# A change to a kernel

A Trainium2 kernel in raw Bass. Each change is traced through the code before it is run; then its result is given, and at the end why.

## The inputs

From the reference program:

~~~python
kernel_name = 'mk_audio_tower_d1_tok_aud1d768_r4_f2a7bf'
~~~

The reference program's inputs, by name, type and shape:

~~~text
x: float32 [16, 120000]
L0_tok_mel_filters: float32 [40, 51]
L0_tok_dct: float32 [13, 40]
L0_tok_w_proj: float32 [13, 192]
L0_tok_b_proj: float32 [192]
L0_attn_U_Q: float32 [96, 192]
L0_attn_V_Q: float32 [192, 96]
L0_attn_U_K: float32 [96, 192]
L0_attn_V_K: float32 [192, 96]
L0_attn_U_V: float32 [96, 192]
L0_attn_V_V: float32 [192, 96]
L0_attn_bias_q: float32 [192]
L0_attn_bias_k: float32 [192]
L0_attn_bias_v: float32 [192]
L0_attn_M_U: float32 [16, 64]
L0_attn_M_V: float32 [64, 16]
L0_ffn_gate_w: float32 [8, 192]
L0_ffn_gate_b: float32 [8]
L0_ffn_W1: float32 [8, 192, 192]
L0_ffn_B1: float32 [8, 192]
L0_ffn_W3: float32 [8, 192, 192]
L0_ffn_B3: float32 [8, 192]
L0_ffn_W2: float32 [8, 96, 192]
L0_ffn_B2: float32 [8, 192]
L0_ffn_Ws1: float32 [192, 192]
L0_ffn_Bs1: float32 [192]
L0_ffn_Ws3: float32 [192, 192]
L0_ffn_Bs3: float32 [192]
L0_ffn_Ws2: float32 [96, 192]
L0_ffn_Bs2: float32 [192]
~~~

## The kernel

This version passes the check below. Parts that the changes do not touch are left out, as marked.

~~~python
import concourse.bass as bass
from concourse import mybir
from contextlib import ExitStack
import itertools
B, T = 16, 120000
FRAME, STEP = 100, 160
NF = 1 + (T - FRAME) // STEP
BINS = FRAME // 2 + 1
NMEL, NMFCC = 40, 13
E, R, RM = 192, 96, 64
H, D = 12, 16
HG, G3 = 4, 3
TP, J = 125, 6
HC = 375
NX, I = 8, 96
NE1 = NX + 1
NFF = NE1 * I
CH = (NFF + 127) // 128
U = 2 * CH
ALPHA, LIMIT, EPS = 1.702, 7.0, 1e-5
XS = 1024.0
SLOTS = 6
QPARTS = ((0, 3, 0), (3, 2, 1), (5, 1, 2))
KPARTS = ((0, 3), (3, 2), (5, 1))
KROWS = SLOTS * D
MROWS = 3
TILES = HG * J
LEAD = TILES + 8
NPAIR = B * G3 * TILES
PV_COLS = ((0, 188), (188, 375), (375, 563), (563, 750))
PV_FROM = HG + 1
PV_LAST = range(len(PV_COLS) * (J - 1), len(PV_COLS) * J)
TURN_O = 3
MT_AT = 18
NPRE, NPREP = 9, 3
PRE_AFTER = {2: (0, 1), 6: (2,), 8: (3,), 10: (4,), 12: (5,), 15: (6,), 17: (7,), 19: (8,)}
PRE_RESTS = {k + 1: tiles[0] - 2 for k, tiles in PRE_AFTER.items() if 2 <= tiles[0] < 6}
PREP_AFTER = {12: (0, 1), 15: (2,)}
def schedule(prep=False, pre=None, a_tiles=TILES):
    tiles = []
    for k in range(TILES):
        tiles.append(("A", k) if k < a_tiles else ("M", k) if k == MT_AT and a_tiles > 15 else None)
        tiles.append(("B", k))
        if prep:
            tiles += [("F", i) for i in PREP_AFTER.get(k, ())]
        if pre is not None:
            tiles += [("P", i, pre) for i in PRE_AFTER.get(k, ())]
    assert len(tiles) % 3 == 0
    return tiles
def first_schedule():
    tiles = [("P", i, 0) for i in range(NPRE)]
    tiles += [("P", i, 1) for i in range(NPRE)]
    tiles += [("A", n - LEAD) for n in range(LEAD)] + [None]
    assert len(tiles) % 3 == 0
    return tiles
class Chain:
    def __init__(self, eng, sem, per):
        self.eng, self.sem, self.k, self.per, self.m = eng, sem, 0, per, 0
    def begin(self, m):
        self.m, self.k = m, 0
    def link(self, ins):
        self.k += 1
        ins.then_inc(self.sem, 1)
        self.eng.wait_ge(self.sem, self.per * self.m + self.k)
    def end(self):
        assert self.per == self.k, (self.per, self.k)
def build(nc, x, melT, dct, w_proj, b_proj, vqT, uqh, vkT, uk, vvT, uv, bqh, bk, bv, muT, mv, gwT, gb,
          w1, b1, w3, b3, w2, b2, dft, ident, tri4, tri8, sel, out):
    fp32, bf16, fp16, i32 = mybir.dt.float32, mybir.dt.bfloat16, mybir.dt.float16, mybir.dt.int32
    ALU, ACT, AX = mybir.AluOpType, mybir.ActivationFunctionType, mybir.AxisListType
    ctx = ExitStack()
    with ctx:
        def sb(name, shape, dt):
            return ctx.enter_context(nc.sbuf_tensor(name, shape, dt))
        def sem(name):
            return ctx.enter_context(nc.semaphore(name))
        h0_dram = nc.dram_tensor("h0_scratch", (B, TP, J * E), fp32, kind="Internal").ap()
        qk_dram = nc.dram_tensor("qk_scratch", (B, 2, 3, E, NF), bf16, kind="Internal").ap()
        v_dram = nc.dram_tensor("v_scratch", (B, TP, J * H * 32), fp32, kind="Internal").ap()
# ... lines 80 to 100 left out
        V = sb("V", [TP, G3, J, HG, 32], fp32)
        vtmp = sb("vtmp", [TP, J, H, 32], fp32)
        OT = sb("OT", [128, NF], fp32)
# ... lines 104 to 167 left out
        def tmp(rows, n):
            nonlocal o_
            o_ += n
            return scratch[0:rows, o_ - n:o_]
# ... lines 172 to 181 left out
        ps = ctx.enter_context(nc.psum_tensor("ps", [128, 8, 512], fp32))
        def slot(s, rows=128, n=HC):
            return ps[0:rows, 2 * s:2 * s + 2, 0:n]
# ... lines 185 to 200 left out
        a_done, max_done, b_done, exp_done, pv_done = sem("a_done"), sem("max_done"), sem("b_done"), sem("exp_done"), sem("pv_done")
# ... lines 202 to 206 left out
        comb_turned, combT_ready, comb_spread = sem("comb_turned"), sem("combT_ready"), sem("comb_spread")
        h1_done, h3_done, h1_copied, hh_ready = sem("h1_done"), sem("h3_done"), sem("h1_copied"), sem("hh_ready")
        xg_ready, tanh_ready, g_ready, w2_done = sem("xg_ready"), sem("tanh_ready"), sem("g_ready"), sem("w2_done")
# ... lines 210 to 212 left out
        def wait(eng, s, value):
            if not isinstance(value, int) or value > 0:
                eng.wait_ge(s, value)
        MUL, ADD, SUB, MAX, MIN = ALU.mult, ALU.add, ALU.subtract, ALU.max, ALU.min
# ... lines 217 to 246 left out
        PLAIN, FIRST = schedule(), first_schedule()
        SECTIONS = (schedule(prep=True), PLAIN, schedule(pre=2))
        LAST_A = NPAIR - LEAD - (NPAIR - 2 * TILES)
        def in_slot(tiles):
            return [(tile, p % 3) for p, tile in enumerate(tiles) if tile is not None]
        block = ctx.enter_context(nc.Block())
        @block.sync
        def _(sp):
            for dst, src in tok_loads:
                sp.dma_start(dst, src).then_inc(tok_loaded, 16)
            def load_frames(b, q):
                src = x[bass.ds(b, 1), :].rearrange("o (p j s) -> (o p) j s", p=TP, j=J)[:, :, 0:FRAME]
                sp.dma_start(frames[:, q], src).then_inc(fr_loaded[q], 16)
            def store_h0(b, q):
                sp.wait_ge(h0_copied, b + 1)
                dst = h0_dram[bass.ds(b, 1)].rearrange("o p e -> (o p) e")
                sp.dma_start(dst, h0t[:, q % 2, :]).then_inc(h0_stored[q % 2], 16)
# ... lines 264 to 280 left out
            def h0_row(m):
                return h0_dram[bass.ds(m, 1)].rearrange("o p (j e) -> (o p) j e", j=J)
            def load_hP(m):
                wait(sp, x_turned, 2 * m)
                sp.dma_start(hP, h0_row(m)).then_inc(hp_loaded, 16)
            def load_hA(m):
                wait(sp, hA_free, m)
                wait(sp, ln2_ready, m)
                sp.dma_start(hA, h0_row(m)).then_inc(ha_loaded, 16)
            def store_parts(m):
                sp.wait_ge(parts_ready, 4 * (m + 1))
                for t in range(4):
                    rows = 128 if t % 2 == 0 else E - 128
                    r0 = 128 * (t % 2)
                    dst = qk_dram[bass.ds(m, 1), t // 2, :, r0:r0 + rows, :].rearrange("o c f t -> (o f) c t")
                    sp.dma_start(dst, parts[0:rows, t]).then_inc(parts_stored, 16)
            def store_v(m):
                sp.wait_ge(v_ready, 3 * (m + 1))
                dst = v_dram[bass.ds(m, 1)].rearrange("o p c -> (o p) c")
                sp.dma_start(dst, vtmp[:].rearrange("p j h c -> p (j h c)")).then_inc(v_stored, 16)
            def load_stacks(m, g):
                free_at = None if isinstance(m, int) and m == 0 else sp.snap(72 * m + 24 * g - 48)
                used_at = None if isinstance(m, int) and m == 0 else sp.snap(18 * m + 6 * g - 12)
                if g == 0:
                    sp.wait_ge(parts_stored, 64 * (m + 1))
                if free_at is not None:
                    sp.wait_ge(b_done, free_at)
                h0 = g * HG * D
                for s0, n, part in QPARTS:
                    for s in range(s0, s0 + n):
                        src = qk_dram[bass.ds(m, 1), 0, part, h0:h0 + HG * D, :].rearrange("o (h d) t -> (o d) h t", h=HG)
                        sp.dma_start(qs[16 * s:16 * s + 16, g, :].rearrange("p (h t) -> p h t", h=HG), src).then_inc(stacks_loaded[g], 16)
                for s0, n in KPARTS:
                    for s in range(s0, s0 + n):
                        src = qk_dram[bass.ds(m, 1), 1, s - s0, h0:h0 + HG * D, :].rearrange("o (h d) t -> (o d) h t", h=HG)
                        sp.dma_start(ks[16 * s:16 * s + 16, g, :].rearrange("p (h t) -> p h t", h=HG), src).then_inc(stacks_loaded[g], 16)
                if g == 0:
                    sp.wait_ge(v_stored, 16 * (m + 1))
                if used_at is not None:
                    sp.wait_ge(pv_done, used_at)
                src = v_dram[bass.ds(m, 1)].rearrange("o p (j c) -> (o p) j c", j=J)[:, :, 128 * g:128 * g + 128]
                sp.dma_start(V[:, g].rearrange("p j h c -> p j (h c)"), src).then_inc(v_loaded[g], 16)
            def load_maxrows(m, g):
                sp.wait_ge(mT_ready, 3 * m + g + 1)
                for c in range(3):
                    dst = qs[KROWS + c:KROWS + c + 1, g, :].rearrange("o (r t) -> o r t", r=TILES)
                    sp.dma_start(dst, mTs[TILES * c:TILES * c + TILES, :]).then_inc(maxrows_loaded[g], 16)
            def store_y(m):
                for n in range(2):
                    sp.wait_ge(y_added, 2 * m + n + 1)
                    dst = out[bass.ds(m, 1)].rearrange("o (p j) e -> (o p) j e", j=J)[:, 3 * n:3 * n + 3, :]
                    sp.dma_start(dst, hB[:, 3 * n:3 * n + 3, :]).then_inc(y_stored, 16)
            def body(b, do_ffn=True, do_pre=True, more=True, nxt=True):
                if do_ffn:
                    load_hA(b)
                load_maxrows(b, 1)
                if nxt:
                    load_stacks(b + 1, 0)
                if do_ffn:
                    store_y(b - 1)
                load_maxrows(b, 2)
                if nxt:
                    load_stacks(b + 1, 1)
                if do_pre and more:
                    load_hP(b + 3)
                if nxt:
                    load_maxrows(b + 1, 0)
                if do_pre:
                    store_parts(b + 2)
                    store_v(b + 2)
                if nxt:
                    load_stacks(b + 1, 2)
            load_hP(1)
            load_hA(0)
            store_parts(0)
            sp.wait_ge(w_split, 4)
            store_v(0)
            for g in range(G3):
                load_stacks(0, g)
            load_hP(2)
            load_maxrows(0, 0)
            store_parts(1)
            store_v(1)
            body(0, do_ffn=False)
            with sp.Fori(1, B - 3) as b:
                body(b)
            body(B - 3, more=False)
            body(B - 2, do_pre=False)
            body(B - 1, do_pre=False, nxt=False)
            store_y(B - 1)
            sp.wait_ge(y_stored, 32 * B)
        @block.gpsimd
        def _(pool):
            def load_w(n):
                _, w, rem = wloads[n]
                for r in range(2):
                    src = w[128:E, :] if rem else w[64 * r:64 * r + 64, :]
                    pool.dma_start(wst[n % 2][64 * r:64 * r + 64, :], src).then_inc(w_loaded[n % 2], 16)
# ... lines 379 to 394 left out
            P_ = nc.gpsimd
            calls = itertools.count()
            def take_wait():
                k = 1 + next(calls) % 63
                P_.tensor_tensor(idle[:, k:k + 1], idle[:, 0:1], idle[:, 0:1], op=MUL)
            chr_, chw = Chain(pool, ch_route, ROUTE_OPS), Chain(pool, ch_ln1, 1)
            def add_attention(b, g):
                pool.wait_ge(norm_done, 3 * b + g + 1)
                if g == 0:
                    pool.wait_ge(ha_loaded, 16 * (b + 1))
                v = hA[:, :, 64 * g:64 * g + 64]
                P_.tensor_tensor(v, v, onrm[:].rearrange("p (j h) d -> p j (h d)", j=J), op=ADD).then_inc(h_added, 1)
            def ffn_norm(m):
                pool.wait_ge(var2_ready, m + 1)
                P_.tensor_tensor(rstd[:, 1, :], ve[:], neghalf[:], op=ALU.pow).then_inc(pow2_done, 1)
                pool.wait_ge(pow2_done, m + 1)
                P_.tensor_tensor(nmr[:], nmean[:], rstd[:, 1, :], op=MUL).then_inc(rstd2_ready, 1)
                wait(pool, y_stored, 32 * m)
                take_wait()
                P_.tensor_copy(hB, hA).then_inc(hA_free, 1)
            def pre_norm(m):
                pool.wait_ge(var1_ready, m + 1)
                chw.begin(m)
                chw.link(P_.tensor_tensor(rstd[:, 0, :], ve[:], neghalf[:], op=ALU.pow))
                chw.end()
                take_wait()
                for j in range(J):
                    ins = P_.tensor_scalar(hP[:, j, :], hP[:, j, :], mvr[:, j, 0:1], rstd[:, 0, j:j + 1], SUB, MUL)
                ins.then_inc(ln1_ready, 1)
            def third_parts(m):
                for t in range(4):
                    rows = 128 if t % 2 == 0 else E - 128
                    pool.wait_ge(part2_ready, 4 * m + t + 1)
                    P_.tensor_tensor(parts[0:rows, t, 2, :], rest[0:rows, t % 2, :], parts[0:rows, t, 1, :], op=SUB).then_inc(parts_ready, 1)
            def fold(dst, src, n):
                while n > 2:
                    n //= 2
                    chr_.link(P_.tensor_tensor(src[..., 0:n], src[..., 0:n], src[..., n:2 * n], op=ADD))
                chr_.link(P_.tensor_tensor(dst, src[..., 0:1], src[..., 1:2], op=ADD))
            def ranks(s, n, tri, dst):
                L = chr_.link
# ... lines 436 to 447 left out
            def route(m):
                L = chr_.link
# ... lines 450 to 485 left out
            for n in range(4, 8):
# ... lines 487 to 495 left out
                if n < 6:
                    pool.wait_ge(w_split, n - 3)
                    load_w(n + 2)
            def body(b, do_ffn=True, do_pre=True):
                if do_ffn:
                    add_attention(b - 1, 2)
                    ffn_norm(b - 1)
                    route(b - 1)
                add_attention(b, 0)
                if do_pre:
                    pre_norm(b + 2)
                add_attention(b, 1)
                if do_pre:
                    third_parts(b + 2)
            pre_norm(1)
            third_parts(0)
            third_parts(1)
            body(0, do_ffn=False)
            with pool.Fori(1, B - 2) as b:
                body(b)
# ... lines 516 to 521 left out
        def _(act):
            def halves(t):
                return t.rearrange("p (n c) -> p n c", n=2)
# ... lines 525 to 527 left out
            def square(b):
                act.wait_ge(dft_done, b + 1)
                if not isinstance(b, int):
                    act.wait_ge(mel_done, b)
                nc.scalar.activation(halves(power), slot(0, FRAME), ACT.Square).then_inc(power_ready, 1)
            def log(b):
                act.wait_ge(mel_done, b + 1)
                if not isinstance(b, int):
                    act.wait_ge(h0_done, b)
                nc.scalar.activation(halves(logm[0:NMEL, :]), slot(1, NMEL), ACT.Ln, bias=lneps[0:NMEL, :]).then_inc(log_ready, 1)
# ... lines 538 to 542 left out
            def pre_tile(m, i, s):
                if i < 2:
                    act.wait_ge(x_turned, 2 * m + i + 1)
                    if i == 0:
                        wait(act, proj_done, 7 * m)
                        nc.scalar.activation(halves(xA[:]), slot(s), ACT.Copy).then_inc(xA_ready, 1)
                    else:
                        nc.scalar.activation(halves(xB[0:65, :]), slot(s, 65), ACT.Copy).then_inc(xB_ready, 1)
                elif i < 6:
                    t = i - 2
                    rows = 128 if t % 2 == 0 else E - 128
                    act.wait_ge(proj_done, 7 * m + t + 1)
                    wait(act, parts_ready, 4 * m + t - 1)
                    nc.scalar.activation(halves(rest[0:rows, t % 2, :]), slot(s, rows), ACT.Copy).then_inc(raw_ready, 1)
                    if t == 0:
                        wait(act, parts_stored, 64 * m)
                    act.wait_ge(raw_ready, 4 * m + t + 1)
                    nc.scalar.activation(parts[0:rows, t, 0, :], rest[0:rows, t % 2, :], ACT.Copy).then_inc(part1_ready, 1)
                else:
                    q = i - 6
                    act.wait_ge(proj_done, 7 * m + q + 5)
                    if q == 0:
                        wait(act, v_stored, 16 * m)
                    src = ps[0:TP, 2 * s, 0:2 * E].rearrange("p (j h d) -> p j h d", j=2, h=H)
                    nc.scalar.activation(vtmp[:, 2 * q:2 * q + 2, :, 0:D], src, ACT.Copy).then_inc(v_ready, 1)
            def second_part(m, t):
                rows = 128 if t % 2 == 0 else E - 128
                act.wait_ge(rest_ready, 4 * m + t + 1)
                nc.scalar.activation(parts[0:rows, t, 1, :], rest[0:rows, t % 2, :], ACT.Copy).then_inc(part2_ready, 1)
            def prep_tile(m, i, s):
                act.wait_ge(x2_turned, 2 * m + i + 1)
                raw, hi = ((xA, x2Ah), (xB, x2B))[i]
                if i == 0:
                    wait(act, h3_done, U * m)
                nc.scalar.activation(halves(raw[:]), slot(s), ACT.Copy).then_inc(x2raw_ready, 1)
                act.wait_ge(x2raw_ready, 2 * m + i + 1)
                nc.scalar.activation(hi[:], raw[:], ACT.Copy).then_inc(x2hi_ready, 1)
            def ffn_apply(m, step):
                if step == 0:
                    act.wait_ge(rstd2_ready, m + 1)
                for j in range(3 * step, 3 * step + 3):
                    ins = nc.scalar.activation(hn2[:, j, 0:E], hA[:, j, :], ACT.Identity, bias=nmr[:, j:j + 1], scale=rstd[:, 1, j:j + 1])
                if step == 1:
                    ins.then_inc(ch_dup, 1)
                    act.wait_ge(ch_dup, m + 1)
                    nc.scalar.activation(hn2[:, :, E:256], hn2[:, :, 128:E], ACT.Copy).then_inc(ln2_ready, 1)
            def gate_exp(m):
                act.wait_ge(logits_ready, m + 1)
                nc.scalar.activation(sc[:], lg[:], ACT.Exp).then_inc(gexp_ready, 1)
            def copy_outputs(b, g):
                act.wait_ge(pv_done, 18 * b + 6 * g + 6)
                wait(act, o_turned, 3 * b + g)
                nc.scalar.activation(halves(OT[:]), slot(3), ACT.Copy).then_inc(o_copied, 1)
            def att(b, g, tiles, before=None, hold=False):
                for tile, s in in_slot(tiles):
                    k = tile[1]
                    if ("F", 0) in tiles and tile[0] == "B":
                        if k in (10, 11):
                            ffn_apply(b - 1, k - 10)
                        if k == 17:
                            gate_exp(b - 1)
                    if tile[0] == "P":
                        pre_tile(b + tile[2], k, s)
                        if 3 <= k < 7:
                            second_part(b + tile[2], k - 3)
                    if tile[0] == "F" and k < 2:
                        prep_tile(b - 1, k, s)
                    if tile[0] != "B":
                        continue
                    i, h = k // HG, k % HG
                    act.wait_ge(b_done, 72 * b + 24 * g + k + 1)
                    wait(act, pv_done, 18 * b + 6 * g + i - 1)
                    nc.scalar.activation(halves(probs[:, i % 2, h, :]), slot(s, TP), ACT.Exp).then_inc(exp_done, 1)
                    if k == 1 and before is not None:
                        copy_outputs(*before)
                if not hold:
                    copy_outputs(b, g)
            def ffn(m, outputs=None):
                for u in range(U):
                    c = u % CH
                    rows = min(128, NFF - 128 * c)
                    act.wait_ge(h1_done, U * m + u + 1)
                    if u >= 2:
                        act.wait_ge(hh_ready, U * m + u - 1)
                    for s in range(2):
                        ins = nc.scalar.activation(h1s[0:rows, u % 2, s, :], ps[0:rows, s, 0:HC], ACT.Identity,
                                                   bias=fb[0:rows, 2, s * CH + c:s * CH + c + 1], scale=wsc[0:rows, 8:9])
                    ins.then_inc(h1_copied, 1)
                    if u == 0 and outputs is not None:
                        copy_outputs(*outputs)
                    if u == 2:
                        act.wait_ge(comb_turned, m + 1)
                        wait(act, comb_spread, U * m)
                        nc.scalar.activation(halves(cTb[:]), slot(3, 4 * NE1), ACT.Copy)
                        wait(act, w2_done, U * m)
                        nc.scalar.activation(halves(cT[:]), slot(3, NE1), ACT.Copy).then_inc(combT_ready, 1)
                    act.wait_ge(xg_ready, U * m + u + 1)
                    nc.scalar.activation(th[0:rows, :], xg[0:rows, :], ACT.Tanh, scale=ALPHA / 2).then_inc(tanh_ready, 1)
            def body(b, sections=SECTIONS):
                first, last = isinstance(b, int) and b == 0, isinstance(b, int) and b == B - 1
                att(b, 0, sections[0], None if first else (b - 1, 2), hold=not first)
                if not first:
                    ffn(b - 1, (b, 0))
                att(b, 1, sections[1], hold=True)
                att(b, 2, sections[2], (b, 1), hold=not last)
            for tile, s in in_slot(FIRST):
                if tile[0] == "P":
                    pre_tile(tile[2], tile[1], s)
                    if 3 <= tile[1] < 7:
                        second_part(tile[2], tile[1] - 3)
            body(0, (PLAIN, PLAIN, SECTIONS[2]))
            with act.Fori(1, B - 2) as b:
                body(b)
            body(B - 2, (SECTIONS[0], PLAIN, PLAIN))
            body(B - 1, (SECTIONS[0], schedule(a_tiles=LAST_A), schedule(a_tiles=0)))
            for step in range(2):
                ffn_apply(B - 1, step)
            for i in range(2):
                prep_tile(B - 1, i, i)
            gate_exp(B - 1)
            ffn(B - 1)
        @block.vector
        def _(dve):
            V_ = nc.vector
            su = Chain(dve, ch_setup, 0)
# ... lines 668 to 670 left out
            def setup_copy(n, dst, rows, cols, scale=1.0):
                dve.wait_ge(setup_pe, n)
                V_.tensor_scalar(dst, ps[0:rows, 7, 0:cols], scale, None, MUL).then_inc(setup_copied, 1)
# ... lines 674 to 679 left out
            def largest(k):
                dve.wait_ge(w_loaded[k % 2], 32 * (k // 2 + 1))
                V_.tensor_reduce(wmx[:, 4 + k:5 + k], wst[k % 2], axis=AX.X, op=MAX, apply_absolute_value=True).then_inc(w_seen, 1)
            def largest_all():
                dve.wait_ge(w_seen, 4)
                dve.wait_ge(late_loaded, 16 * len(late_loads))
                V_.tensor_reduce(wmx[:, 0:1], wmx[:, 4:8], axis=AX.X, op=MAX)
                V_.tensor_reduce(wmx[:, 1:2], gstage, axis=AX.X, op=MAX, apply_absolute_value=True).then_inc(setup_amax, 1)
            def scales():
                dve.wait_ge(setup_pool, 3)
# ... lines 690 to 704 left out
            def copy_frames(b):
                dve.wait_ge(fr_turned, b + 1)
                wait(dve, dft_done, b)
                V_.tensor_copy(frT.rearrange("p (n c) -> p n c", n=2), slot(0, FRAME)).then_inc(frT_ready, 1)
            def copy_h0(b, q, stored):
                dve.wait_ge(h0_done, b + 1)
                if stored is not None:
                    dve.wait_ge(h0_stored[q], stored)
                V_.tensor_copy(h0t[:, q, :].rearrange("p (n c) -> p n c", n=3), ps[0:TP, 4:7, 0:2 * E]).then_inc(h0_copied, 1)
            chp, cha, chn, chf, chl = (Chain(dve, s, n) for s, n in (
                (ch_pre, 2), (ch_att, 3), (ch_norm, 1), (ch_ffn, 1 + 3 * U), (ch_ln2, 2)))
            def ln_stats(src, j0, n):
                for j in range(j0, j0 + n):
                    ins = V_.bn_stats(st[:, j, :], src[:, j, :])
                return ins
            def ln_var(ch, scale, var_ready):
                V_.memset(ve[:], 0.0)
                for j in range(J):
                    ins = V_.bn_aggr(mvr[:, j, :], st[:, j, :])
                ch.link(ins)
                V_.tensor_scalar(nmean[:], mvr[:, :, 0], -1.0, None, MUL)
                V_.tensor_scalar(ve[:], mvr[:, :, 1], EPS, scale, ADD, MUL).then_inc(var_ready, 1)
            def pre_norm(m, step):
                if step == 0:
                    chp.begin(m)
                    dve.wait_ge(hp_loaded, 16 * (m + 1))
                if step < 3:
                    ins = ln_stats(hP, 2 * step, 2)
                    if step == 2:
                        chp.link(ins)
                if step == 3:
                    ln_var(chp, 1.0, var1_ready)
                    chp.end()
# ... lines 738 to 759 left out
            def pre_rest(m, t):
                rows = 128 if t % 2 == 0 else E - 128
                r_ = rest[0:rows, t % 2, :]
                dve.wait_ge(part1_ready, 4 * m + t + 1)
                V_.tensor_tensor(r_, r_, parts[0:rows, t, 0, :], op=SUB).then_inc(rest_ready, 1)
            def amax(a, s, n):
                dve.wait_ge(a_done, a + 1)
                V_.tensor_reduce(negm[:, n:n + 1], slot(s, TP), axis=AX.XY, op=MAX, negate=True).then_inc(max_done, 1)
            def max_parts(G):
                cha.begin(G)
                dve.wait_ge(max_done, 24 * G + 24)
                wait(dve, max_turned, G)
                cha.link(V_.tensor_copy(mpart[:, 0, :], negm[:]))
                cha.link(V_.tensor_tensor(mres[:], negm[:], mpart[:, 0, :], op=SUB))
                cha.link(V_.tensor_copy(mpart[:, 1, :], mres[:]))
                V_.tensor_tensor(mpart[:, 2, :], mres[:], mpart[:, 1, :], op=SUB).then_inc(mparts_ready, 1)
                cha.end()
            def copy_mT(G, s, a, before):
                dve.wait_ge(max_turned, G + 1)
                if a is not None:
                    dve.wait_ge(a_done, a + 1)
                if before is not None:
                    dve.wait_ge(*before)
                V_.tensor_copy(mTs[:], ps[0:3 * TILES, 2 * s + 1, 384:384 + 63].bitcast(bf16)[:, 0:TP]).then_inc(mT_ready, 1)
            def norm(b, g, step):
                G = 3 * b + g
# ... lines 786 to 797 left out
            def ffn_norm(m, step):
                if step == 0:
                    chl.begin(m)
                    dve.wait_ge(h_added, 3 * m + 3)
                if step < 3:
                    ins = ln_stats(hA, 2 * step, 2)
                    if step == 2:
                        chl.link(ins)
                if step == 3:
                    dve.wait_ge(ln1_ready, min(m + 3, B) if isinstance(m, int) else m + 3)
                    ln_var(chl, XS ** -2, var2_ready)
                    chl.end()
            def ffn_low(m, i):
                dve.wait_ge(x2hi_ready, 2 * m + i + 1)
                if i == 0:
                    V_.tensor_tensor(x2Al[:], xA[:], x2Ah[:], op=SUB).then_inc(x2lo_ready, 1)
                else:
                    V_.tensor_tensor(x2B[64:128, :], xB[64:128, :], x2B[64:128, :], op=SUB).then_inc(x2lo_ready, 1)
            def ffn_logits(m, s):
                chf.begin(m)
                dve.wait_ge(gate_done, m + 1)
                V_.tensor_scalar(lg[:], ps[0:TP, 2 * s, 0:J * NX].rearrange("p (j e) -> p j e", j=J), wsc[0:TP, 7:8], None,
                                 MUL).then_inc(gate_read, 1)
                dve.wait_ge(gate_read, m + 1)
                chf.link(V_.tensor_reduce(rj[:, 0, :], lg[:], axis=AX.X, op=MAX))
                V_.tensor_tensor(lg[:], lg[:], rj[:, 0, :, None].broadcast_to([TP, J, NX]), op=SUB).then_inc(logits_ready, 1)
            def att(b, g, tiles, pre=False):
                before = None if (isinstance(b, int) and b == 0 and g == 0) else (b, g - 1) if g > 0 else (b - 1, 2)
                for tile, s in in_slot(tiles):
                    kind, k = tile[0], tile[1]
                    if k == MT_AT and kind in "AM":
                        copy_mT(3 * b + g + 1, s, 72 * b + 24 * g + k + LEAD if kind == "A" else None,
                                (maxrows_loaded[g], 48 * (b + 1)))
                    if kind == "A":
                        amax(72 * b + 24 * g + k + LEAD, s, (k + LEAD) % TILES)
                        if k == 15:
                            max_parts(3 * b + g + 1)
                    if kind == "F" and k == 2:
                        ffn_logits(b - 1, s)
                    if kind == "B":
                        if before is not None and k == 4:
                            norm(*before, 0)
                            norm(*before, 1)
                        if ("F", 0) in tiles:
                            if 5 <= k < 9:
                                ffn_norm(b - 1, k - 5)
                            if k in (13, 14):
                                ffn_low(b - 1, k - 13)
                        if pre and 6 <= k < 10:
                            pre_norm(b + 2, k - 6)
                        t = PRE_RESTS.get(k)
                        if ("P", 0, 2) in tiles and t is not None:
                            pre_rest(b + 2, t)
            def swiglu(m, u):
                c = u % CH
                rows = min(128, NFF - 128 * c)
                dve.wait_ge(h3_done, U * m + u + 1)
                dve.wait_ge(h1_copied, U * m + u + 1)
                for s in range(2):
                    ins = V_.scalar_tensor_tensor(hh[0:rows, s, :], ps[0:rows, 2 + s, 0:HC], fb[0:rows, 3, s * CH + c:s * CH + c + 1],
                                                  h1s[0:rows, u % 2, s, :], op0=ADD, op1=MUL)
                ins.then_inc(hh_ready, 1)
                dve.wait_ge(hh_ready, U * m + u + 1)
                V_.tensor_scalar(xg[0:rows, :], hh[0:rows, 0, :], LIMIT, None, MIN).then_inc(xg_ready, 1)
                chf.link(V_.tensor_scalar(xl[0:rows, :], hh[0:rows, 1, :], LIMIT, -LIMIT, MIN, MAX))
            def gate_product(m, u):
                c = u % CH
                rows = min(128, NFF - 128 * c)
                dve.wait_ge(xg_ready, U * m + u + 1)
                dve.wait_ge(tanh_ready, U * m + u + 1)
                chf.link(V_.scalar_tensor_tensor(ga[0:rows, :], th[0:rows, :], 1.0, xg[0:rows, :], op0=ADD, op1=MUL))
                chf.link(V_.scalar_tensor_tensor(gt[0:rows, u % 2, :], xl[0:rows, :], 1.0, ga[0:rows, :], op0=ADD, op1=MUL))
            def weigh(m, u):
                c = u % CH
                rows = min(128, NFF - 128 * c)
                dve.wait_ge(comb_spread, U * m + u + 1)
                if u >= 3:
                    dve.wait_ge(w2_done, U * m + u - 2)
                V_.tensor_tensor(gg[0:rows, u % 3, :], ps[0:rows, 4, 0:HC], gt[0:rows, u % 2, :], op=MUL).then_inc(g_ready, 1)
            def add_y(m, n):
                dve.wait_ge(w2_done, U * m + CH * (n + 1))
                dve.wait_ge(hA_free, m + 1)
                v = hB[:, 3 * n:3 * n + 3, :]
                V_.tensor_tensor(v, ps[0:TP, 5:8, 0:E], v, op=ADD).then_inc(y_added, 1)
            def ffn(m):
                for u in range(U):
                    if u == CH + 3:
                        add_y(m, 0)
                    swiglu(m, u)
                    if u >= 2:
                        weigh(m, u - 2)
                    gate_product(m, u)
                weigh(m, U - 2)
                weigh(m, U - 1)
                add_y(m, 1)
                chf.end()
            def body(b, sections=SECTIONS):
                att(b, 0, sections[0])
                if not (isinstance(b, int) and b == 0):
                    ffn(b - 1)
                att(b, 1, sections[1], pre=("P", 0, 2) in sections[2])
                att(b, 2, sections[2])
            for tile, s in in_slot(FIRST):
                kind, k = tile[0], tile[1]
                if kind == "A":
                    n = k + LEAD
                    if n == TILES + 2:
                        copy_mT(0, s, n, None)
                    amax(n, s, n % TILES)
                    if n == TILES - 1:
                        max_parts(0)
                if kind == "P" and 3 <= k < 7:
                    pre_rest(tile[2], k - 3)
                if kind == "P" and k == 2 and tile[2] == 0:
                    for step in range(4):
                        pre_norm(1, step)
            body(0, (PLAIN, PLAIN, SECTIONS[2]))
            with dve.Fori(1, B - 2) as b:
                body(b)
            body(B - 2, (SECTIONS[0], PLAIN, PLAIN))
            body(B - 1, (SECTIONS[0], schedule(a_tiles=LAST_A), schedule(a_tiles=0)))
            for step in range(2):
                norm(B - 1, 2, step)
            for step in range(4):
                ffn_norm(B - 1, step)
            ffn_low(B - 1, 0)
            ffn_low(B - 1, 1)
            ffn_logits(B - 1, 2)
            ffn(B - 1)
        @block.tensor
        def _(pe):
            def mm(o, l, r, start=True, stop=True):
                return nc.tensor.matmul(o, l, r, start=start, stop=stop)
            def b7(rows, c0, c1):
                return ps[0:rows, 7, c0:c1]
# ... lines 933 to 951 left out
            def halves(s, rows, l, r):
                for q in range(2):
                    ins = mm(slot(s, rows)[:, q, :], l, r[:, HC * q:HC * q + HC])
                return ins
            def turn_frames(b, q, loaded):
                pe.wait_ge(fr_loaded[q], loaded)
                if not (isinstance(b, int) and b == 0):
                    pe.wait_ge(power_ready, b)
                for j in range(J):
                    ins = nc.tensor.transpose(ps[0:FRAME, j // 3, TP * (j % 3):TP * (j % 3) + TP], frames[:, q, j, :], idf[0:TP, 0:TP])
                ins.then_inc(fr_turned, 1)
            def transform(b):
                pe.wait_ge(frT_ready, b + 1)
                halves(0, FRAME, dfts[:], frT).then_inc(dft_done, 1)
            def energies(b):
                pe.wait_ge(power_ready, b + 1)
                if not (isinstance(b, int) and b == 0):
                    pe.wait_ge(log_ready, b)
                halves(1, NMEL, melS[:], power).then_inc(mel_done, 1)
            def project(b):
                pe.wait_ge(log_ready, b + 1)
                if not (isinstance(b, int) and b == 0):
                    pe.wait_ge(h0_copied, b)
                for j in range(J):
                    ins = mm(ps[0:TP, 4 + j // 2, E * (j % 2):E * (j % 2) + E], logm[0:NMEL + 1, TP * j:TP * j + TP], wc[0:NMEL + 1, :])
                ins.then_inc(h0_done, 1)
            def token_step(b, q, loaded, setup=(None, None, None)):
                turn_frames(b + 1, q, loaded)
                if setup[0]:
                    setup_product(setup[0])
                energies(b)
                if setup[1]:
                    setup_product(setup[1])
                transform(b + 1)
                if setup[2]:
                    setup_product(setup[2])
                project(b)
# ... lines 989 to 999 left out
            def turn(src, c0, cols, s):
                for j in range(J):
                    ins = nc.tensor.transpose(ps[0:cols, 2 * s + j // 3, TP * (j % 3):TP * (j % 3) + TP], src[:, j, c0:c0 + cols], idf[0:TP, 0:TP])
                return ins
            def pre_tile(m, i, s):
                if i < 2:
                    if i == 0:
                        pe.wait_ge(ln1_ready, m + 1)
                    turn(hn1, 128 * i, (128, 65)[i], s).then_inc(x_turned, 1)
                elif i < 6:
                    w = (wq, wk)[(i - 2) // 2]
                    f0, rows = (0, 128) if i % 2 == 0 else (128, E - 128)
                    if i == 2:
                        pe.wait_ge(xA_ready, m + 1)
                        pe.wait_ge(xB_ready, m + 1)
                    for q in range(2):
                        mm(slot(s, rows)[:, q, :], w[:, 0, f0:f0 + rows], xA[:, HC * q:HC * q + HC], True, False)
                        ins = mm(slot(s, rows)[:, q, :], w[0:65, 1, f0:f0 + rows], xB[0:65, HC * q:HC * q + HC], False, True)
                    ins.then_inc(proj_done, 1)
                else:
                    for j in (2 * i - 12, 2 * i - 11):
                        o = ps[0:TP, 2 * s, E * (j % 2):E * (j % 2) + E]
                        mm(o, xA[:, TP * j:TP * j + TP], wv[:, 0, :], True, False)
                        ins = mm(o, xB[0:65, TP * j:TP * j + TP], wv[0:65, 1, :], False, True)
                    ins.then_inc(proj_done, 1)
            def prep_tile(m, i, s):
# ... lines 1026 to 1029 left out
                else:
                    pe.wait_ge(x2hi_ready, 2 * m + 2)
                    pe.wait_ge(x2lo_ready, 2 * m + 2)
                    for j in range(J):
                        c = slice(TP * j, TP * j + TP)
                        o = ps[0:TP, 2 * s, NX * j:NX * j + NX]
                        mm(o, x2Ah[:, c], gwh[:, 0, :], True, False)
                        mm(o, x2Ah[:, c], gwl[:, 0, :], False, False)
                        mm(o, x2Al[:, c], gwh[:, 0, :], False, False)
                        mm(o, x2B[:, c], gwh[:, 1, :], False, False)
                        ins = mm(o, x2B[:, c], gwl[:, 1, :], False, True)
                    ins.then_inc(gate_done, 1)
            def a_tile(g, n, s):
                h, j = n // J, n % J
                for q in range(2):
                    ins = mm(slot(s, TP)[:, q, :], qs[0:KROWS, g, NF * h + TP * j:NF * h + TP * j + TP],
                             ks[0:KROWS, g, NF * h + HC * q:NF * h + HC * q + HC])
                ins.then_inc(a_done, 1)
            def b_tile(g, k, s):
                i, h = k // HG, k % HG
                K = KROWS + MROWS
                for q in range(2):
                    ins = mm(slot(s, TP)[:, q, :], ks[0:K, g, NF * h + TP * i:NF * h + TP * i + TP],
                             qs[0:K, g, NF * h + HC * q:NF * h + HC * q + HC])
                ins.then_inc(b_done, 1)
            def turn_maxima(G, s):
                pe.wait_ge(mparts_ready, G + 1)
                nc.tensor.transpose(ps[0:3 * TILES, 2 * s + 1, 384:384 + 63].bitcast(bf16)[:, 0:TP],
                                    mpart[:].rearrange("p c r -> p (c r)"), idb[0:TP, 0:TP]).then_inc(max_turned, 1)
# ... lines 1059 to 1071 left out
            def turn_outputs(G):
                pe.wait_ge(o_copied, G + 1)
                for j in range(J):
                    ins = nc.tensor.transpose(ps[0:TP, 6 + j // 3, 128 * (j % 3):128 * (j % 3) + 128], OT[:, TP * j:TP * j + TP], idf[:])
                ins.then_inc(o_turned, 1)
            def slot_read(tiles, p, b, g, before):
                while p >= 3:
                    p -= 3
                    if tiles[p] is not None:
                        return wait(pe, *tile_read(tiles[p], b, g))
                if before is not None:
                    tiles, b, g = before
                    return slot_read(tiles, len(tiles) + p, b, g, None)
            def pv_parts(b, g, parts):
                for n in parts:
                    pv(b, g, n // len(PV_COLS), n % len(PV_COLS))
            def att(b, g, tiles, before, tail=None, pending=None, hold=False):
                first = isinstance(b, int) and b == 0 and g == 0
                for p, tile in enumerate(tiles):
                    if tile is None:
                        continue
                    kind, k, s = tile[0], tile[1], p % 3
                    slot_read(tiles, p, b, g, before)
                    if k == MT_AT and kind in "AM":
                        turn_maxima(3 * b + g + 1, s)
                    if kind == "A":
                        gn, n = (g + 1 + (k + 8) // TILES) % 3, (k + LEAD) % TILES
                        if n == 0:
                            pe.wait_ge(stacks_loaded[gn], 192 * (b + 1 + (1 if g + 2 > 2 else 0)))
                        a_tile(gn, n, s)
                    if kind == "P":
                        pre_tile(b + tile[2], k, s)
                    if kind == "F":
                        prep_tile(b - 1, k, s)
                    if kind == "B":
                        if k == 0:
                            pe.wait_ge(maxrows_loaded[g], 48 * (b + 1))
                        b_tile(g, k, s)
                        if k == TURN_O and not first:
                            turn_outputs(3 * b + g - 1)
                    if pending is not None and kind in "AB" and k < 2:
                        if ("A", k) in tiles:
                            pv_parts(*pending, (PV_LAST[2 * k + (kind == "B")],))
                        elif kind == "B":
                            pv_parts(*pending, PV_LAST[2 * k:2 * k + 2])
                    if kind == ("A" if ("A", k) in tiles else "B") and k > PV_FROM:
                        if k == PV_FROM + 1:
                            pv_parts(b, g, (0,))
                        pv_parts(b, g, (k - PV_FROM,))
                    if tail is not None and k == 0:
                        ffn_tail(tail, 0 if kind == "A" else 1)
                pv_parts(b, g, range(TILES - PV_FROM, PV_LAST[0]))
                if not hold:
                    pv_parts(b, g, PV_LAST)
            def first_product(m, u, which, s):
                n, c = u // CH, u % CH
                rows = min(128, NFF - 128 * c)
                t = slice(HC * n, HC * n + HC)
                for q in range(2):
                    f = slice(NFF * q + 128 * c, NFF * q + 128 * c + rows)
                    o = slot(s, rows)[:, q, :]
                    mm(o, wAh[:, which, f], x2Ah[:, t], True, False)
                    mm(o, wAl[:, which, f], x2Ah[:, t], False, False)
                    mm(o, wAh[:, which, f], x2Al[:, t], False, False)
                    mm(o, wBh[:, which, f], x2B[:, t], False, False)
                    ins = mm(o, wBl[:, which, f], x2B[:, t], False, True)
                return ins
            def spread(m, u):
                n, c = u // CH, u % CH
                rows = min(128, NFF - 128 * c)
                if u == 0:
                    pe.wait_ge(combT_ready, m + 1)
                else:
                    pe.wait_ge(g_ready, U * m + u)
                mm(ps[0:rows, 4, 0:HC], selb[:, 128 * c:128 * c + rows], cTb[:, HC * n:HC * n + HC]).then_inc(comb_spread, 1)
            def second_product(m, u):
                n, c = u // CH, u % CH
                rows = min(128, NFF - 128 * c)
                if c == 0:
                    if n == 1:
                        pe.wait_ge(y_added, 2 * m + 1)
                    for jj in range(3):
                        t = slice(HC * n + TP * jj, HC * n + TP * jj + TP)
                        mm(ps[0:TP, 5 + jj, 0:E], cT[:, t], b2s[:], True, False)
                pe.wait_ge(g_ready, U * m + u + 1)
                for jj in range(3):
                    ins = mm(ps[0:TP, 5 + jj, 0:E], gg[0:rows, u % 3, TP * jj:TP * jj + TP], w2s[0:rows, c, :], False, c == CH - 1)
                ins.then_inc(w2_done, 1)
            def ffn(m, before=None):
                for u in range(U):
                    if u > 0:
                        pe.wait_ge(h1_copied, U * m + u)
                    elif before is not None:
                        slot_read(before[0], len(before[0]), before[1], before[2], None)
                    first_product(m, u, 0, 0).then_inc(h1_done, 1)
                    if u == 0 and before is not None:
                        slot_read(before[0], len(before[0]) + 1, before[1], before[2], None)
                    if u == 2 and before is not None:
                        pe.wait_ge(o_copied, 3 * before[1] + before[2] + 1)
                    if u == 2:
                        pe.wait_ge(comb_ready, m + 1)
                        for j in range(J):
                            ins = nc.tensor.transpose(ps[0:72, 6 + j // 3, TP * (j % 3):TP * (j % 3) + TP], cw[:, j, :], idf[0:TP, 0:TP])
                        ins.then_inc(comb_turned, 1)
                    if u > 0:
                        pe.wait_ge(hh_ready, U * m + u)
                    first_product(m, u, 1, 1).then_inc(h3_done, 1)
                    if u == 0 and before is not None:
                        pv_parts(before[1], before[2], PV_LAST)
                    if u >= 2:
                        spread(m, u - 2)
                    if u >= 3:
                        second_product(m, u - 3)
            def ffn_tail(m, step):
                if step == 0:
                    spread(m, U - 2)
                    second_product(m, U - 3)
                else:
                    spread(m, U - 1)
                    second_product(m, U - 2)
                    second_product(m, U - 1)
                    pe.wait_ge(y_added, 2 * m + 2)
            def body(b, sections=SECTIONS, before=None):
                before0 = before if before is not None else (SECTIONS[2], b - 1, 2)
                first, last = isinstance(b, int) and b == 0, isinstance(b, int) and b == B - 1
                att(b, 0, sections[0], before0, pending=None if first else (b - 1, 2), hold=not first)
                if first:
                    att(b, 1, sections[1], (sections[0], b, 0), hold=True)
                else:
                    ffn(b - 1, (sections[0], b, 0))
                    pe.wait_ge(h1_copied, U * b)
                    pe.wait_ge(hh_ready, U * b)
                    att(b, 1, sections[1], None, tail=b - 1, hold=True)
                att(b, 2, sections[2], (sections[1], b, 1), pending=(b, 1), hold=not last)
            for p, tile in enumerate(FIRST):
                if tile is None:
                    continue
                slot_read(FIRST, p, 0, 0, None)
                if tile[0] == "P":
                    pre_tile(tile[2], tile[1], p % 3)
                else:
                    n = tile[1] + LEAD
                    if n % TILES == 0:
                        pe.wait_ge(stacks_loaded[n // TILES], 192)
                    if n == TILES + 2:
                        turn_maxima(0, p % 3)
                    a_tile(n // TILES, n % TILES, p % 3)
            body(0, (PLAIN, PLAIN, SECTIONS[2]), (FIRST, 0, 0))
            with pe.Fori(1, B - 2) as b:
                body(b)
            body(B - 2, (SECTIONS[0], PLAIN, PLAIN))
            body(B - 1, (SECTIONS[0], schedule(a_tiles=LAST_A), schedule(a_tiles=0)), (PLAIN, B - 2, 2))
            pe.wait_ge(exp_done, NPAIR)
            turn_outputs(3 * B - 1)
            pe.wait_ge(norm_done, 3 * B)
            for i in range(NPREP):
                prep_tile(B - 1, i, i)
            ffn(B - 1)
            ffn_tail(B - 1, 0)
            ffn_tail(B - 1, 1)
ROUTE_OPS = 34
def kernel(**inputs):
# ... lines 1234 to 1236 left out
    def a(name):
        return np.asarray(inputs[name])
    def both(per_expert, shared):
        cols = []
        for s in range(2):
            p = per_expert[:, :, s::2]
            cols += [p.transpose(1, 0, 2).reshape(p.shape[1], NX * I), shared[:, s::2]]
        return np.concatenate(cols, axis=1)
    def by_chunk(bias):
        z = np.zeros((2, CH * 128), bias.dtype)
        z[:, 0:NFF] = bias.reshape(2, NFF)
        return z.reshape(2 * CH, 128).T
# ... lines 1249 to 1273 left out
    for name, v in arrays.items():
        v = np.ascontiguousarray(v)
        fed["in_" + name] = v
        aps[name] = nc.dram_tensor("in_" + name, v.shape, mybir.dt.from_np(v.dtype), kind="ExternalInput").ap()
    aps["out"] = nc.dram_tensor("out", (B, NF, E), mybir.dt.float32, kind="ExternalOutput").ap()
# ... lines 1279 to 1281 left out
~~~

## The check

Each version is built for the chip and then run in the instruction-level simulator with its race detector on. The run must end, and the outputs must be finite and agree with the reference within bounds. A version can fail by a data race, a semaphore race, a deadlock, NaN or inf, wrong values, a read of memory that it has not written, or a refusal by the build. The simulator fills memory that was never written with NaN and refuses most reads of bytes that still belong to an earlier tile. The race detector takes semaphore waits and drains, with what follows from them, as order. Queue order serves between TensorE's matmuls and transposes, except in the row-tile case below; on another engine it does not order a compute instruction's write after an earlier compute instruction's read, whatever the distance. It also counts as data races, when nothing orders them, two engines on one PSUM bank and 32-partition quadrant, reads included; two matmuls from different row tiles of one tiling mode into one bank and quadrant; and two Pool instructions in which different Q7 cores both read or both write the same 16 partitions, the cores being counted from each operand's start partition. A wait on an engine's compute instruction covers its earlier compute instructions. Most reads of SBUF or PSUM bytes last written under another tensor's name are refused, padding included.

## Change 1, to the kernel above

~~~diff
--- before.py
+++ after.py
@@ -35,7 +35,7 @@
 NPRE, NPREP = 9, 3
 PRE_AFTER = {2: (0, 1), 6: (2,), 8: (3,), 10: (4,), 12: (5,), 15: (6,), 17: (7,), 19: (8,)}
 PRE_RESTS = {k + 1: tiles[0] - 2 for k, tiles in PRE_AFTER.items() if 2 <= tiles[0] < 6}
-PREP_AFTER = {12: (0, 1), 15: (2,)}
+PREP_AFTER = {14: (0, 1), 19: (2,)}
 def schedule(prep=False, pre=None, a_tiles=TILES):
     tiles = []
     for k in range(TILES):
@@ -336,11 +336,11 @@
                 load_maxrows(b, 1)
                 if nxt:
                     load_stacks(b + 1, 0)
-                if do_ffn:
-                    store_y(b - 1)
                 load_maxrows(b, 2)
                 if nxt:
                     load_stacks(b + 1, 1)
+                if do_ffn:
+                    store_y(b - 1)
                 if do_pre and more:
                     load_hP(b + 3)
                 if nxt:
@@ -597,9 +597,9 @@
                 for tile, s in in_slot(tiles):
                     k = tile[1]
                     if ("F", 0) in tiles and tile[0] == "B":
-                        if k in (10, 11):
-                            ffn_apply(b - 1, k - 10)
-                        if k == 17:
+                        if k in (11, 12):
+                            ffn_apply(b - 1, k - 11)
+                        if k == 21:
                             gate_exp(b - 1)
                     if tile[0] == "P":
                         pre_tile(b + tile[2], k, s)
@@ -640,11 +640,11 @@
                     nc.scalar.activation(th[0:rows, :], xg[0:rows, :], ACT.Tanh, scale=ALPHA / 2).then_inc(tanh_ready, 1)
             def body(b, sections=SECTIONS):
                 first, last = isinstance(b, int) and b == 0, isinstance(b, int) and b == B - 1
-                att(b, 0, sections[0], None if first else (b - 1, 2), hold=not first)
+                att(b, 0, sections[0], None if first else (b - 1, 2), hold=True)
+                att(b, 1, sections[1], (b, 0), hold=not first)
                 if not first:
-                    ffn(b - 1, (b, 0))
-                att(b, 1, sections[1], hold=True)
-                att(b, 2, sections[2], (b, 1), hold=not last)
+                    ffn(b - 1, (b, 1))
+                att(b, 2, sections[2], hold=not last)
             for tile, s in in_slot(FIRST):
                 if tile[0] == "P":
                     pre_tile(tile[2], tile[1], s)
@@ -841,8 +841,8 @@
                         if ("F", 0) in tiles:
                             if 5 <= k < 9:
                                 ffn_norm(b - 1, k - 5)
-                            if k in (13, 14):
-                                ffn_low(b - 1, k - 13)
+                            if k in (15, 16):
+                                ffn_low(b - 1, k - 15)
                         if pre and 6 <= k < 10:
                             pre_norm(b + 2, k - 6)
                         t = PRE_RESTS.get(k)
@@ -893,9 +893,9 @@
                 chf.end()
             def body(b, sections=SECTIONS):
                 att(b, 0, sections[0])
+                att(b, 1, sections[1], pre=("P", 0, 2) in sections[2])
                 if not (isinstance(b, int) and b == 0):
                     ffn(b - 1)
-                att(b, 1, sections[1], pre=("P", 0, 2) in sections[2])
                 att(b, 2, sections[2])
             for tile, s in in_slot(FIRST):
                 kind, k = tile[0], tile[1]
@@ -1119,6 +1119,8 @@
                             pv_parts(b, g, (0,))
                         pv_parts(b, g, (k - PV_FROM,))
                     if tail is not None and k == 0:
+                        if ("A", 0) not in tiles:
+                            ffn_tail(tail, 0)
                         ffn_tail(tail, 0 if kind == "A" else 1)
                 pv_parts(b, g, range(TILES - PV_FROM, PV_LAST[0]))
                 if not hold:
@@ -1194,15 +1196,15 @@
             def body(b, sections=SECTIONS, before=None):
                 before0 = before if before is not None else (SECTIONS[2], b - 1, 2)
                 first, last = isinstance(b, int) and b == 0, isinstance(b, int) and b == B - 1
-                att(b, 0, sections[0], before0, pending=None if first else (b - 1, 2), hold=not first)
+                att(b, 0, sections[0], before0, pending=None if first else (b - 1, 2), hold=True)
+                att(b, 1, sections[1], (sections[0], b, 0), pending=(b, 0), hold=not first)
                 if first:
-                    att(b, 1, sections[1], (sections[0], b, 0), hold=True)
+                    att(b, 2, sections[2], (sections[1], b, 1), hold=True)
                 else:
-                    ffn(b - 1, (sections[0], b, 0))
+                    ffn(b - 1, (sections[1], b, 1))
                     pe.wait_ge(h1_copied, U * b)
                     pe.wait_ge(hh_ready, U * b)
-                    att(b, 1, sections[1], None, tail=b - 1, hold=True)
-                att(b, 2, sections[2], (sections[1], b, 1), pending=(b, 1), hold=not last)
+                    att(b, 2, sections[2], None, tail=b - 1, hold=not last)
             for p, tile in enumerate(FIRST):
                 if tile is None:
                     continue
~~~

### Trace

1. The diff, in order.
- `PREP_AFTER`: F0 and F1 now follow B14, F2 follows B19. PSUM slots of later section-0 tiles shift.
- sync `body`: `store_y(b - 1)` goes behind `load_maxrows(b, 2)` and `load_stacks(b + 1, 1)`.
- ACT `att`: `ffn_apply` at B11/B12, `gate_exp` at B21.
- ACT `body`: FFN after section 1; `copy_outputs(b, 0)` inside section 1, `(b, 1)` inside the FFN.
- DVE `att`: `ffn_low` at B15/B16. DVE `body`: FFN after section 1.
- PE `att`: both tail steps at B0 if A0 is absent.
- PE `body`: FFN and tail sit around section 2; held PV parts move.

2. Slots in section 0. The list has 48+3=51 entries, so the `% 3` assert holds. B14 is p=29, F0 p=30 (slot 0), F1 p=31 (slot 1), A15 p=32, A18 p=38 (slot 2), B19 p=41, F2 p=42 (slot 0), A20 p=43. Before F0 stands p=27 (B13), before F1 p=28 (A14), before F2 p=39 (B18). `slot_read` walks the same list, so its target moves too (`tile_read` is left out). The maxima transpose now lands in bank 5, columns 384-447; `copy_mT(..., s, ...)` receives the same `s` and precedes the `amax` whose `max_done` follows it. `ffn_logits(b - 1, s)` also takes its slot from the list.

3. Can the later prep tiles lock up? PE F0 needs hn2, which ACT finishes at B12, before B14's exp. DVE `ffn_norm` step 3 is at B8, so `rstd2_ready` can come before ACT's B11. ACT copies F0/F1 after B14; DVE `ffn_low` at B15/B16 waits `x2hi_ready`; PE F2 after B19 waits `x2lo_ready`. In between PE needs `mparts_ready` at A18, which DVE gives at A15, ahead of its first `ffn_low`. DVE computes logits at F2, and ACT asks for them at B21. Every wait points backward in the tile order.

4. sync queue, middle trip b=5. `load_maxrows(5, 1)` needs `mT_ready` 17, from section 0. `load_stacks(6, 0)` needs `b_done` 384 and `pv_done` 96: the last four PV parts of (5,0) are now issued at k<2 of section 1. A16 of section 1 wants `stacks_loaded[0]` 192*7, which follows. `load_maxrows(5, 2)` needs `mT_ready` 18, from k=18 of section 1. `load_stacks(6, 1)` needs `b_done` 408 and `pv_done` 102; the held parts of (5,1) run in `ffn` at u=0. None of these needs y.

5. `store_y(4)` needs `y_added` 9 and 10. The second needs `w2_done` from the tail, issued after B0 of section 2, and B0 waits `maxrows_loaded[2]` 288. That load is now ahead of `store_y` on sync, so no cycle forms. `load_stacks(6, 1)` is also ahead, so A16 of section 2 is served. Pool's `y_stored` 32*m wait for m=5 comes in body 6 and is met by this store; `load_hA(6)` then waits `hA_free` 6.

6. Held outputs, b=0. ACT: section 0 holds; section 1 copies (0,0) after B1 and (0,1) at its end; section 2 holds. PE: section 0 holds, section 1 has `pending=(b, 0)` and no hold, section 2 holds, body 1 drains (0,2). For b≥1: (b,0) drains in section 1, (b,1) in the FFN, (b,2) in the next section 0; for b=15 the last drains at once. Each G gets one copy and one set of parts. `turn_outputs(3b+1)` at B3 of section 2 waits `o_copied` 3b+2, supplied before.

7. Banks 6-7 at the FFN. The comb transposes at u=2 wait `o_copied` 3b+2, which comes after PV of (b,1). Slots 0 and 1 use `slot_read(sections[1], 48 / 49)`: p=45 (B22) and p=46 (A23). Slot 2 has B23 at p=47; its exp precedes the copy counted by `o_copied`, and a wait on that ACT copy covers ACT's earlier compute instructions. Thus bank 4 (`spread`, u=2) and bank 5 (u=3) are free. The tail ends with `y_added` 2m+2 before p=2 touches slot 2 and before the transpose at B3.

8. Last trip, b=15. Section 1 has 16 A tiles: p=46 is None, so slot 1 falls to p=43 (B21); M18 still makes `mT_ready` 48. Section 2 has no A. PE skips p=0, issues B0 in slot 1 (freed by the `hh_ready` wait), then tail 0 and tail 1 in order. p=3 finds slot 0 freed by `h1_copied`; p=5 follows `y_added`. Tail step 0 would otherwise be lost; the added `if` runs it once. With A0 present it does not fire at B0, so no doubling in other trips.

9. Does DVE now overwrite `ve`, `nmean` or `mvr` too early? `pre_norm(b+2)` at B9 of section 1 used to follow an FFN, whose `add_y` waited `hA_free`. That guard now comes after it. Pool still reads `ve` and `nmean` in `ffn_norm(b-1)`, incrementing `rstd2_ready`. ACT waits it, writes hn2, raises `ln2_ready`; PE turns hn2, ACT raises `x2hi_ready`, and DVE waits that in `ffn_low` at B15 of section 0. PE's wait inside `prep_tile` is left out, but ACT alone suffices: `x2hi_ready` follows the `rstd2_ready` wait on ACT. So Pool's reads are ordered before the memset. Pool's `var2_ready` wait puts DVE's own earlier reads of `mvr` in the same chain. The next `ffn_norm(b)` waits `ln1_ready` b+3, protecting Pool's use for b+2.

10. Other shared data. xA is read by `ffn_low(b-1)` and rewritten by ACT in section 2's P tiles; the FFN's `xg_ready` waits lie between. x2Ah and x2B are rewritten only after `h3_done` U*m, set by the previous FFN. probs: section 1, i=1 waits `pv_done` 18b+6, satisfied after the pending parts at B1, before B4. Pool's sequence route, add (b,0), pre_norm, add (b,1) agrees with DVE: norm(b,0) at B4 of section 1, norm(b,1) at B4 of section 2. Pool's pre_norm needs `var1_ready` and blocks nobody in the FFN, since route is ahead of it. `norm` and PV's own waits are left out; nothing printed shows a dependence on the FFN's place.

11. Chain counts (`1 + 3 * U`, 2, 3, 1) are unchanged per batch, as are DMA increment totals, so no wait can be met by a new increment.

12. Forecast: no fault follows from the printed lines. The riskiest new access is the memset of `ve` in section 1, closed by `act.wait_ge(rstd2_ready, m + 1)` and `dve.wait_ge(x2hi_ready, 2 * m + i + 1)`. The next riskiest, the cycle through B0 and `store_y`, is closed by `load_maxrows(b, 2)` standing ahead of the store. A pass is expected.

Verdict before the run: it passes the check (chance of passing: 87 in 100).

### Result

The version failed with a data race.

~~~text
PsumBankConflict: PSUM bank conflict (core 0): PE WRITE(ps) and the earlier Activation READ(ps) both use PSUM bank 4, partitions 0-31, and nothing orders them: the earlier instruction is Activation instruction #278 and engine PE is only synchronized with Activation instructions through #277.
Prior Instruction I-2154 : ACT Activation wait:S[pv_done]>=R[Activation_tmp_2141] out=[dt.float32@big_set+1500:[[6000, 125], [1, 750]]] in=[dt.float32@ps_set+2048:[[4096, 125], [512, 2], [1, 375]], 0, 1, 0] func=ActivationFunctionType.Exp  update:S[exp_done]++1
Current Instruction I-8126 :  PE Matmult wait:S[g_ready]>=R[PE_tmp_8042] out=[dt.float32@ps_set+2048:[[4096, 96], [1, 375]]] in=[dt.bfloat16@cTb_set+375:[[750, 36], [1, 375]], dt.bfloat16@selb_set+768:[[896, 36], [1, 96]]] start_tensor_calc=True stop_tensor_calc=True tile_size=(64, 128) tile_position=(0, 0)  update:S[comb_spread]++1
~~~

## Trying a fix

The message sets a PE matmul writing PSUM bank 4 against an earlier ACT Exp reading it. Offset 768 in `selb`, 96 rows and offset 375 in `cTb` give c=6 and n=1, so u=13: `spread(m, U - 1)` of tail step 1. Probs offset 1500 is i=0, h=2, hence B2, at p=5 in slot 2, banks 4 and 5. The tail should be over after B0. But `if tail is not None and k == 0:` tests no kind. The change moves `tail=b - 1` to section 2, whose loop list holds `("P", 0, 2)` behind B2. That tile has k 0, so step 1 runs a second time, while B2's exp is unordered. It would also raise `comb_spread` and `w2_done` again. A repair must confine the tail to A0 and B0. The other `k` tests in PE `att` already name kinds; a wait would only hide the repetition.

~~~diff
--- before.py
+++ after.py
@@ -1119,5 +1119,5 @@
                             pv_parts(b, g, (0,))
                         pv_parts(b, g, (k - PV_FROM,))
-                    if tail is not None and k == 0:
+                    if tail is not None and k == 0 and kind in "AB":
                         if ("A", 0) not in tiles:
                             ffn_tail(tail, 0)
~~~

In loop trips A0 now runs tail step 0 and B0 step 1, and P0 runs neither, so bank 4 is left before A1 and the counts per batch are 14 again. In trip 14 the section is plain; in trip 15 B0 alone runs both steps once. No wait or access is added. What remains is that the first fault hid a later one in the moved FFN, in `norm`, `pv` or `tile_read`, whose lines are left out. Chance of passing: 86 in 100.

The patched version passed the check.

The run confirms that the data race is gone and that no second fault showed behind it; the patched version was not run on a chip. The patch cures the fault: P0 no longer starts a tail step, while A0 and B0 keep theirs. It adds no order and gives up neither an overlap nor a part of the change. The printed code shows no other place to mend; that the lines left out hold no further fault rests on the run.

## Why change 1 failed

Two engines must be kept in order on one PSUM bank and 32-partition quadrant. The check states this rule, and the Trainium skill's page on PSUM gives the same one. On a chip a run could be harmed too: that page says that two such accesses at the same time raise `PSUM_COLLISION`, with mostly wrong reads.

`slot_read` orders PE only behind the reader of the slot that the new tile takes. For P0 at p=6 that is B1 at p=3, so B2's slot stays unguarded, and the `g_ready` wait was already met by the tail's first run. Before the change the tail went with `sections[1]`, PLAIN in the loop, where only A0 and B0 have `k` 0.

The trace in hindsight. Step 8 went wrong. It concluded "With A0 present it does not fire at B0, so no doubling in other trips", judging only the added `if`. The guard around it was never run over the tile kinds of section 2, although `PRE_AFTER = {2: (0, 1), ...}` with `("P", i, pre)` shows a tile with `k` 0 right after B2.

The conclusion of step 11, that no wait can be met by a new increment, is false too, though its chain counts and DMA totals stand: each repeated tail step adds one `comb_spread` and two `w2_done`, on which later waits count. Step 7 took the tail as finished before p=2, which holds only for its first run. Step 12 is therefore wrong as well: a fault does follow from the printed lines, and the riskiest new access was the tail's write to bank 4 at P0. In step 2 the maxima transpose spans 63 words, columns 384 to 446, not 447.

To carry over. When a call that hangs on a tile index moves to a section with another tile list, run its guard over every tile kind of the new list and count how often it fires.
